# A change to a kernel

A Trainium2 kernel in Tile for eight cores. Each change is traced through the code before it is run; then its result is given, and at the end why.

## The inputs

From the reference program:

~~~python
kernel_name = 'mk_seq_postln_d1_jaxref_r4_711e97'
~~~

The reference program's inputs, by name, type and shape, before any split over the cores:

~~~text
L0_attn_x: bfloat16 [2, 2048, 256]
L0_attn_Wq: bfloat16 [256, 512]
L0_attn_Wk: bfloat16 [256, 512]
L0_attn_Wv: bfloat16 [256, 256]
L0_attn_Wo: bfloat16 [256, 256]
L0_attn_lambda_q1: bfloat16 [16]
L0_attn_lambda_k1: bfloat16 [16]
L0_attn_lambda_q2: bfloat16 [16]
L0_attn_lambda_k2: bfloat16 [16]
L0_attn_gamma: bfloat16 [256]
L0_attn_beta: bfloat16 [256]
L0_ffn_rn_g: bfloat16 [256]
L0_ffn_rn_b: bfloat16 [256]
L0_ffn_router_w: bfloat16 [8, 256]
L0_ffn_router_b: bfloat16 [8]
L0_ffn_ln_g: bfloat16 [8, 256]
L0_ffn_ln_b: bfloat16 [8, 256]
L0_ffn_w1: bfloat16 [8, 256, 1024]
L0_ffn_b1: bfloat16 [8, 1024]
L0_ffn_w2: bfloat16 [8, 1024, 256]
L0_ffn_b2: bfloat16 [8, 256]
~~~

## The kernel

This version passes the check below.

~~~python
import math
import numpy as np
import concourse.bass as bass
import concourse.tile as tile
from concourse import mybir
F32 = mybir.dt.float32
BF = mybir.dt.bfloat16
I32 = mybir.dt.int32
U32 = mybir.dt.uint32
ALU = mybir.AluOpType
ACT = mybir.ActivationFunctionType
AX = mybir.AxisListType
PSUM = bass.MemoryType.PSUM
N_CORES = 8
B, S, D, H, E, I = 2, 2048, 256, 16, 8, 1024
HD = 16
QN = 512
NB = 4
KT = 16
CH = 3
EPS = 1e-5
LAMBDA_INIT = 0.8 - 0.6 * math.exp(-0.3 * 11)
def input_shard_spec():
    return {"L0_attn_x": ("core_a", None, None)}
def kernel(tc: tile.TileContext, ins: dict, outs: list) -> None:
    nc = tc.nc
    x = ins["L0_attn_x"]
    out = outs[0]
    g = {k.replace("L0_attn_", "").replace("L0_ffn_", ""): v for k, v in ins.items()}
    mask_np = np.zeros((128, 2), np.float32)
    for p in range(128):
        mask_np[p, (p // 16) % 2] = 1.0
    mask_d = nc.inline_tensor(mask_np, name="mask_c")
    sel_np = np.zeros((E, E, 128), np.float32)
    for e in range(E):
        sel_np[e, e, :] = 1.0 / 256.0
    sel_d = nc.inline_tensor(sel_np, name="sel_c")
    ind_np = np.zeros((128, 8), np.float32)
    for p in range(128):
        ind_np[p, p // 16] = 1.0
    ind_d = nc.inline_tensor(ind_np, name="ind_c")
    iota_d = nc.inline_tensor(np.tile(np.arange(8, dtype=np.float32), (128, 1)), name="iota_c")
    from contextlib import ExitStack
    with ExitStack() as st:
        cp = st.enter_context(tc.tile_pool(name="const", bufs=1))
        wp = st.enter_context(tc.tile_pool(name="work", bufs=2))
        pp = st.enter_context(tc.tile_pool(name="probs", bufs=4))
        psb = st.enter_context(tc.tile_pool(name="psb", bufs=1, space=PSUM))
        psa = st.enter_context(tc.tile_pool(name="psa", bufs=1, space=PSUM))
        psm = st.enter_context(tc.tile_pool(name="psm", bufs=1, space=PSUM))
        early = ExitStack()
        ep = early.enter_context(tc.tile_pool(name="early", bufs=1))
        ew = early.enter_context(tc.tile_pool(name="earlyw", bufs=4))
        sp = early.enter_context(tc.tile_pool(name="slowp", bufs=2))
        bigc = [0]
        BANK = 2048
        def big(nm):
            o = bigc[0] % 2 * CH
            bigc[0] += 1
            return psb.tile([128, CH * 512], F32, name=nm, tag=f"big{o}", offset=o * BANK)
        def small(nm, nb):
            o = bigc[0] % 2 * CH
            if nb == 1:
                o += 2
            return psb.tile([128, nb * 512], F32, name=nm, tag=f"sm{o}", offset=o * BANK)
        def misc(shape, dt=F32, nm="misc"):
            return psm.tile(shape, dt, name=nm, tag="misc")
        def load_w(nm, cols, eng, pool):
            t = pool.tile([128, 2, cols], BF, name="w_" + nm)
            eng.dma_start(out=t[:], in_=g[nm][:, :].rearrange("(k p) c -> p k c", p=128))
            return t
        wk = load_w("Wk", 512, nc.scalar, ep)
        mask = cp.tile([128, 2], F32, name="mask")
        nc.scalar.dma_start(out=mask[:], in_=mask_d[:, :])
        wz = cp.tile([128, 512], BF, name="wz")
        nc.vector.memset(wz[:], 0.5)
        pid = nc.sync.partition_id()
        xg = []
        for j in range(4):
            t = ep.tile([128, 4, D], BF, name=f"xg{j}")
            off = ((pid + j) % 4) * 512
            nc.sync.dma_start(out=t[:], in_=x[0, bass.ds(off, 512), :].rearrange("(t p) d -> p t d", p=128))
            xg.append(t)
            if j == 0:
                wq = load_w("Wq", 512, nc.sync, ep)
                wv = load_w("Wv", 256, nc.sync, ep)
        identf = cp.tile([128, 128], F32, name="identf")
        nc.gpsimd.memset(identf[:], 0.0)
        nc.gpsimd.affine_select(out=identf[:], in_=identf[:], pattern=[[-1, 128]], compare_op=ALU.not_equal, fill=1.0, base=0, channel_multiplier=1)
        ident = cp.tile([128, 128], BF, name="ident")
        nc.vector.tensor_copy(out=ident[:], in_=identf[:])
        V = [cp.tile([128, 4, H, 32], BF, name=f"v{j}") for j in range(4)]
        for j in range(4):
            nc.gpsimd.memset(V[j][:], 0.0)
            nc.gpsimd.memset(V[j][:, :, :, HD:HD + 1], 1.0)
        ones = cp.tile([128, 128], BF, name="ones")
        nc.gpsimd.memset(ones[:], 1.0)
        nhalf = cp.tile([128, 2], F32, name="nhalf")
        nc.gpsimd.memset(nhalf[:], -0.5)
        econ = cp.tile([128, 1], F32, name="econ")
        nc.gpsimd.memset(econ[:], math.e)
        lam_in = cp.tile([128, 4, HD], BF, name="lam_in")
        for i, nm in enumerate(["lambda_q1", "lambda_k1", "lambda_q2", "lambda_k2"]):
            nc.sync.dma_start(out=lam_in[:, i, :], in_=g[nm][None, :].broadcast_to([128, HD]))
        ind = cp.tile([128, 8], BF, name="ind")
        nc.gpsimd.dma_start(out=ind[:], in_=ind_d[:, :])
        bet = cp.tile([128, D], BF, name="bet")
        nc.sync.dma_start(out=bet[:], in_=g["beta"][None, :].broadcast_to([128, D]))
        prm = cp.tile([32, D], BF, name="prm")
        nc.gpsimd.memset(prm[:], 0.0)
        nc.sync.dma_start(out=prm[0:8, :], in_=g["ln_g"][:, :])
        nc.sync.dma_start(out=prm[8:16, :], in_=g["ln_b"][:, :])
        nc.sync.dma_start(out=prm[16:24, :], in_=g["router_w"][:, :])
        nc.sync.dma_start(out=prm[24:25, :], in_=g["rn_g"][None, :])
        nc.sync.dma_start(out=prm[25:26, :], in_=g["rn_b"][None, :])
        gam = cp.tile([128, D], BF, name="gam")
        nc.sync.dma_start(out=gam[:], in_=g["gamma"][None, :].broadcast_to([128, D]))
        rb = cp.tile([128, E], BF, name="rb")
        nc.sync.dma_start(out=rb[:], in_=g["router_b"][None, :].broadcast_to([128, E]))
        wo = load_w("Wo", 256, nc.sync, cp)
        iota = cp.tile([128, 8], F32, name="iota")
        nc.sync.dma_start(out=iota[:], in_=iota_d[:, :])
        b1 = cp.tile([E, I], BF, name="b1")
        nc.sync.dma_start(out=b1[:], in_=g["b1"][:, :])
        sel = cp.tile([E, E, 128], BF, name="sel")
        nc.gpsimd.dma_start(out=sel[:], in_=sel_d[:, :, :])
        b2 = cp.tile([E, D], BF, name="b2")
        nc.sync.dma_start(out=b2[:], in_=g["b2"][:, :])
        w1 = []
        w2 = []
        for e in range(E):
            t = cp.tile([128, 2, I], BF, name=f"w1_{e}")
            nc.sync.dma_start(out=t[:], in_=g["w1"][e].rearrange("(k p) c -> p k c", p=128))
            w1.append(t)
        for e in range(E):
            t = cp.tile([128, 8, D], BF, name=f"w2_{e}")
            nc.sync.dma_start(out=t[:], in_=g["w2"][e].rearrange("(i p) d -> p i d", p=128))
            w2.append(t)
        xT = [ep.tile([128, 2, 512], BF, name=f"xT{j}") for j in range(4)]
        xb = cp.tile([128, NB, D], F32, name="xb")
        KTt = [[cp.tile([128, 512], BF, name=f"kt{m}_{j}") for j in range(4)] for m in range(4)]
        QZ = [cp.tile([128, 2, QN], BF, name=f"qz{m}") for m in range(4)]
        def transpose_x(j, split=False):
            ps = misc([128, 2, 512], BF, "xt_ps")
            for t in range(4):
                for k in range(2):
                    nc.tensor.transpose(ps[:, k, t * 128:(t + 1) * 128], xg[j][:, t, k * 128:(k + 1) * 128], ident[:])
            nc.vector.tensor_copy(out=xT[j][:], in_=ps[:])
        def q_mm(ps, m, c0, c1):
            for k in range(2):
                nc.tensor.matmul(ps, lhsT=wq[:, k, m * 128:(m + 1) * 128], rhs=xT[0][:, k, c0:c1], start=(k == 0), stop=(k == 1))
        def q_proj(m, c0, c1, ps):
            q_mm(ps, m, c0, c1)
            for s in range(2):
                nc.vector.tensor_scalar(out=QZ[m][:, s, c0:c1], in0=ps, scalar1=mask[:, s:s + 1], scalar2=None, op0=ALU.mult)
        def k_proj(ps, m, j, eng=None):
            for k in range(2):
                nc.tensor.matmul(ps, lhsT=wk[:, k, m * 128:(m + 1) * 128], rhs=xT[j][:, k, :], start=(k == 0), stop=(k == 1))
            if eng is None:
                nc.vector.tensor_copy(out=KTt[m][j][:], in_=ps)
            else:
                nc.scalar.copy(out=KTt[m][j][:], in_=ps)
        def v_proj(ps, j, h, act=False):
            for t in range(2):
                for k in range(2):
                    nc.tensor.matmul(ps[:, t * 256:(t + 1) * 256], lhsT=xT[j][:, k, (2 * h + t) * 128:(2 * h + t + 1) * 128], rhs=wv[:, k, :],
                                     start=(k == 0 and t == 0), stop=(k == 1), skip_group_check=True)
            dst = V[j][:, 2 * h:2 * h + 2, :, 0:HD]
            src = ps.rearrange("p (t h d) -> p t h d", t=2, h=H)
            if act:
                nc.scalar.copy(out=dst, in_=src)
            else:
                nc.vector.tensor_copy(out=dst, in_=src)
        ET = mybir.EngineType
        st.enter_context(tc.manual_schedule(engines={ET.PE, ET.Activation, ET.DVE}))
        def warm(ps, n):
            for _ in range(n):
                nc.tensor.matmul(ps, lhsT=wz[:, 0:128], rhs=wz[:], start=True, stop=True, skip_group_check=True)
        wps = psa.tile([128, 512], F32, name="acc")
        warm(wps[:], 9)
        transpose_x(0)
        k_proj(big("k0_ps")[:, 0:512], 0, 0, eng="act")
        q_proj(0, 0, 128, wps[:, 0:128])
        def startup_piece(ci, ps):
            if ci == 0:
                v_proj(ps, 0, 0)
                transpose_x(1)
            elif ci == 1:
                v_proj(ps, 0, 1)
            elif ci == 2:
                k_proj(ps, 0, 1)
                transpose_x(2)
            elif ci == 3:
                v_proj(ps, 1, 0)
            elif ci == 4:
                v_proj(ps, 1, 1)
            elif ci == 5:
                k_proj(ps, 0, 2)
                transpose_x(3)
            elif ci == 6:
                v_proj(ps, 2, 0)
            elif ci == 7:
                v_proj(ps, 2, 1)
            elif ci == 8:
                k_proj(ps, 0, 3)
            elif ci == 9:
                v_proj(ps, 3, 0)
            elif ci == 10:
                v_proj(ps, 3, 1)
            elif ci == 11:
                q_proj(0, 128, 512, ps[:, 0:384])
            elif ci == 12:
                q_proj(1, 0, 512, ps)
        nlam = cp.tile([128, 1], F32, name="nlam")
        def lam_fn():
            prod = wp.tile([128, 2, HD], F32, name="lprod")
            lsum = wp.tile([128, 2], F32, name="lsum")
            lv = lam_in[:].rearrange("p (a b) d -> p a b d", a=2)
            nc.vector.tensor_tensor(out=prod[:], in0=lv[:, :, 0, :], in1=lv[:, :, 1, :], op=ALU.mult)
            nc.vector.tensor_reduce(out=lsum[:], in_=prod[:], axis=AX.X, op=ALU.add)
            nc.scalar.activation(out=lsum[:], in_=lsum[:], func=ACT.Exp)
            nc.vector.tensor_tensor(out=nlam[:], in0=lsum[:, 1:2], in1=lsum[:, 0:1], op=ALU.subtract)
            nc.vector.tensor_scalar(out=nlam[:], in0=nlam[:], scalar1=-LAMBDA_INIT, scalar2=None, op0=ALU.add)
        prmT = cp.tile([128, 2, 32], F32, name="prmT")
        dgb = cp.tile([128, 2, E], F32, name="dgb")
        rwT = cp.tile([128, 2, E], F32, name="rwT")
        rbias = cp.tile([128, E], F32, name="rbias")
        hold = {}
        def prep_params():
            ps = misc([128, 2, 32], BF, "prm_ps")
            for k in range(2):
                nc.tensor.transpose(ps[:, k, :], prm[:, k * 128:(k + 1) * 128], ident[0:32, 0:32])
            nc.vector.tensor_copy(out=prmT[:], in_=ps[:])
            nc.vector.tensor_tensor(out=dgb[:], in0=prmT[:, :, 8:16], in1=prmT[:, :, 0:8], op=ALU.subtract)
            nc.vector.tensor_scalar(out=dgb[:], in0=dgb[:], scalar1=1.0 / 256.0, scalar2=None, op0=ALU.mult)
            for k in range(2):
                nc.vector.tensor_scalar(out=rwT[:, k, :], in0=prmT[:, k, 16:24], scalar1=prmT[:, k, 24:25], scalar2=None, op0=ALU.mult)
            for k in range(2):
                bb = wp.tile([128, 128], F32, name="rnb_b")
                nc.vector.tensor_scalar(out=bb[:], in0=ones[:], scalar1=prmT[:, k, 25:26], scalar2=None, op0=ALU.mult)
                hold["rnb", k] = bb
        def prep_params2():
            ps = misc([128, E], F32, "rb_ps")
            for k in range(2):
                nc.tensor.matmul(ps[:], lhsT=hold["rnb", k][:], rhs=prmT[:, k, 16:24], start=(k == 0), stop=(k == 1))
            nc.vector.tensor_tensor(out=rbias[:], in0=ps[:], in1=rb[:], op=ALU.add)
            for b in range(NB):
                nc.gpsimd.tensor_tensor(out=xb[:, b, :], in0=xg[0][:, b, :], in1=bet[:], op=ALU.add)
        def prep_w1a(e):
            for k in range(2):
                bb = wp.tile([128, 128], BF, name=f"dgb_b{k}")
                nc.vector.tensor_scalar(out=bb[:], in0=ones[:], scalar1=dgb[:, k, e:e + 1], scalar2=None, op0=ALU.mult)
                hold["dgb", e, k] = bb
        def prep_w1(e, h):
            ps = misc([128, 512], F32, "beta_ps")
            for k in range(2):
                bb = hold["dgb", e, k]
                nc.tensor.matmul(ps[:], lhsT=bb[:], rhs=w1[e][:, k, h * 512:(h + 1) * 512], start=(k == 0), stop=False)
            nc.tensor.matmul(ps[:], lhsT=sel[:, e, :], rhs=b1[:, h * 512:(h + 1) * 512], start=False, stop=True)
            for k in range(2):
                sl = w1[e][:, k, h * 512:(h + 1) * 512]
                nc.vector.scalar_tensor_tensor(out=sl, in0=sl, scalar=prmT[:, k, e:e + 1], in1=ps[:], op0=ALU.mult, op1=ALU.add)
        def rsqrt(v, n):
            y = wp.tile([128, n], F32, name=f"rs_o{n}")
            nc.gpsimd.tensor_tensor(out=y[:], in0=v, in1=nhalf[:, 0:n], op=ALU.pow)
            return y[:]
        def stats(src):
            s6 = wp.tile([128, 6], F32, name="bn6")
            mv = wp.tile([128, 2], F32, name="bn2")
            nc.vector.bn_stats(out=s6[:], in_=src)
            nc.vector.bn_aggr(out=mv[:], in_=s6[:])
            return mv
        asb = [cp.tile([128, D], BF, name=f"asb{b}") for b in range(NB)]
        def fin_a(b, m, acc):
            asv = wp.tile([128, 256], F32, name="asv")
            nc.vector.tensor_copy(out=asv[:], in_=acc[:, 0:256])
            hold["asv", b, m] = asv
        def fin_b(b, m):
            asv = hold.pop(("asv", b, m))
            ps = misc([128, 2, 128], F32, "den_ps")
            for s in range(2):
                nc.tensor.transpose(ps[:, s, :], asv[:, s * 128:(s + 1) * 128], identf[:])
            av4 = ps[:].rearrange("p s (h d) -> p s h d", d=32)
            rec = wp.tile([128, 2, 4], F32, name="rec")
            nc.vector.reciprocal(out=rec[:], in_=av4[:, :, :, HD])
            nc.vector.tensor_scalar(out=rec[:, 1, :], in0=rec[:, 1, :], scalar1=nlam[:, 0:1], scalar2=None, op0=ALU.mult)
            tmp = wp.tile([128, 2, 4, HD], F32, name="atmp")
            nc.vector.tensor_tensor(out=tmp[:], in0=av4[:, :, :, 0:HD], in1=rec[:].unsqueeze(3).broadcast_to([128, 2, 4, HD]), op=ALU.mult)
            nc.vector.tensor_tensor(out=asb[b][:, m * 64:(m + 1) * 64].rearrange("p (a d) -> p a d", a=4), in0=tmp[:, 0], in1=tmp[:, 1], op=ALU.add)
            if b > 0:
                nc.vector.copy_predicated(out=asb[b][:, m * 64:(m + 1) * 64], mask=flag[:].broadcast_to([128, 64]), data=aslow[b][:, m * 64:(m + 1) * 64])
        GROUPS = [(0, 1), (2,), (3,)]
        GOF = {0: (0, 0), 1: (0, 1), 2: (1, 0), 3: (2, 0)}
        xnT = [cp.tile([128, 2, 128 * len(gr)], BF, name=f"xnT{i}") for i, gr in enumerate(GROUPS)]
        comb = [cp.tile([128, E], F32, name=f"comb{b}") for b in range(NB)]
        yac = [cp.tile([128, D], F32, name=f"yac{b}") for b in range(NB)]
        yout = [cp.tile([128, D], BF, name=f"yout{b}") for b in range(NB)]
        aslow = [cp.tile([128, D], BF, name=f"aslow{b}") for b in range(NB)]
        for b in range(NB):
            nc.gpsimd.memset(aslow[b][:], 0.0)
        red = cp.tile([8, 4, 8], F32, name="red")
        flag = cp.tile([128, 1], I32, name="flag")
        LIM = (4.0 * 60.0) ** 2
        def g_sq(m, j):
            srcs = [KTt[m][j][:]] if j < 4 else [QZ[m][:, s, :] for s in range(2)]
            for i, src in enumerate(srcs):
                sq = ew.tile([128, 512], BF, name="ksq")
                nc.gpsimd.tensor_tensor(out=sq[:], in0=src, in1=src, op=ALU.mult)
                hold["sq", m, j, i] = sq
        def g_sq2(m, j):
            ps = misc([8, 512], F32, "sq_ps")
            n = 1 if j < 4 else 2
            for i in range(n):
                nc.tensor.matmul(ps[:], lhsT=ind[:], rhs=hold["sq", m, j, i][:], start=(i == 0), stop=(i == n - 1))
            nc.vector.tensor_reduce(out=red[:, m, j:j + 1], in_=ps[:], axis=AX.X, op=ALU.max)
        def g_flag():
            bd = wp.tile([8, 4], F32, name="g_bd")
            nc.vector.tensor_reduce(out=bd[:], in_=red[:, :, 0:4], axis=AX.X, op=ALU.max)
            nc.vector.tensor_tensor(out=bd[:], in0=bd[:], in1=red[:, :, 4], op=ALU.mult)
            nc.vector.tensor_scalar(out=bd[:], in0=bd[:], scalar1=LIM, scalar2=None, op0=ALU.is_le)
            ok = wp.tile([8, 1], F32, name="g_ok")
            nc.vector.tensor_reduce(out=ok[:], in_=bd[:], axis=AX.X, op=ALU.min)
            nc.vector.tensor_scalar(out=ok[:], in0=ok[:], scalar1=-1.0, scalar2=1.0, op0=ALU.mult, op1=ALU.add)
            un = wp.tile([8, 128], BF, name="g_un")
            nc.vector.tensor_scalar(out=un[:], in0=ones[0:8, :], scalar1=ok[:, 0:1], scalar2=None, op0=ALU.mult)
            ps = misc([128, 1], F32, "fl_ps")
            nc.tensor.matmul(ps[:], lhsT=un[:], rhs=ones[0:8, 0:1], start=True, stop=True)
            nc.vector.tensor_copy(out=flag[:], in_=ps[:])
        def slow_head(ps, pt, b, m, hh, s, t0):
            rows = slice(32 * hh, 32 * hh + 32)
            h = m * 4 + hh
            qs = QZ[m][rows, s, b * 128:(b + 1) * 128]
            mx = sp.tile([128, 4], F32, name="sl_mx")
            for j in range(4):
                nc.tensor.matmul(ps[:, 0:512], lhsT=qs, rhs=KTt[m][j][rows, :], start=True, stop=True)
                nc.vector.tensor_reduce(out=mx[:, j:j + 1], in_=ps[:, 0:512], axis=AX.X, op=ALU.max)
            nm = sp.tile([128, 1], F32, name="sl_nm")
            nc.vector.tensor_reduce(out=nm[:], in_=mx[:], axis=AX.X, op=ALU.max)
            nc.vector.tensor_scalar(out=nm[:], in0=nm[:], scalar1=-0.25, scalar2=None, op0=ALU.mult)
            o = ps[:, 1024:1024 + 32]
            for j in range(4):
                nc.tensor.matmul(ps[:, 0:512], lhsT=qs, rhs=KTt[m][j][rows, :], start=True, stop=True)
                p = sp.tile([128, 512], BF, name="sl_p")
                nc.scalar.activation(out=p[:], in_=ps[:, 0:512], func=ACT.Exp, scale=0.25, bias=nm[:, 0:1])
                for t in range(4):
                    nc.tensor.transpose(pt[:, t * 128:(t + 1) * 128], p[:, t * 128:(t + 1) * 128], ident[:])
                pT = sp.tile([128, 512], BF, name="sl_pT")
                nc.vector.tensor_copy(out=pT[:], in_=pt[:])
                for t in range(4):
                    nc.tensor.matmul(o, lhsT=pT[:, t * 128:(t + 1) * 128], rhs=V[j][:, t, h, :], start=(j == 0 and t == 0), stop=(j == 3 and t == 3))
            r = sp.tile([128, 1], F32, name="sl_r")
            nc.vector.reciprocal(out=r[:], in_=ps[:, 1024 + HD:1024 + HD + 1])
            if s == 0:
                nc.vector.tensor_scalar(out=t0[:], in0=ps[:, 1024:1024 + HD], scalar1=r[:, 0:1], scalar2=None, op0=ALU.mult)
            else:
                nc.vector.tensor_scalar(out=r[:], in0=r[:], scalar1=nlam[:, 0:1], scalar2=None, op0=ALU.mult)
                nc.vector.scalar_tensor_tensor(out=aslow[b][:, h * HD:(h + 1) * HD], in0=ps[:, 1024:1024 + HD], scalar=r[:, 0:1], in1=t0[:],
                                               op0=ALU.mult, op1=ALU.add)
        def g_if():
            fv = nc.values_load(flag[0:1, 0:1], engines=[ET.PE, ET.Activation, ET.DVE])
            ps = big("sl_ps")
            pt = misc([128, 512], BF, "sl_pt")
            with tc.If(fv > 0):
                for b in range(NB):
                    for m in range(4):
                        for hh in range(4):
                            t0 = sp.tile([128, HD], F32, name="sl_t0")
                            for s in range(2):
                                slow_head(ps, pt, b, m, hh, s, t0)
        T = {}
        def p0(b):
            if b == 0:
                nc.vector.copy_predicated(out=asb[b][:], mask=flag[:].broadcast_to([128, D]), data=aslow[b][:])
            ps = misc([128, 2, 128], BF, "at_ps")
            for k in range(2):
                nc.tensor.transpose(ps[:, k, :], asb[b][:, k * 128:(k + 1) * 128], ident[:])
            aT = wp.tile([128, 2, 128], BF, name="aT")
            nc.vector.tensor_copy(out=aT[:], in_=ps[:])
            T[b] = [aT]
        def p1(b):
            aT, = T[b]
            ps = misc([128, D], F32, "wo_ps")
            for k in range(2):
                nc.tensor.matmul(ps[:], lhsT=aT[:, k, :], rhs=wo[:, k, :], start=(k == 0), stop=(k == 1))
            mv = stats(ps[:])
            ve = wp.tile([128, 1], F32, name="ve")
            nc.vector.tensor_scalar(out=ve[:], in0=mv[:, 1:2], scalar1=EPS, scalar2=None, op0=ALU.add)
            r = rsqrt(ve[:], 1)
            t = wp.tile([128, D], F32, name="ln_t")
            nc.vector.scalar_tensor_tensor(out=t[:], in0=ps[:], scalar=mv[:, 0:1], in1=gam[:], op0=ALU.subtract, op1=ALU.mult)
            y = wp.tile([128, D], F32, name="ln_y")
            nc.vector.scalar_tensor_tensor(out=y[:], in0=t[:], scalar=r, in1=xb[:, b, :], op0=ALU.mult, op1=ALU.add)
            mv = stats(y[:])
            vv = wp.tile([128, 2], F32, name="vv")
            nc.vector.tensor_scalar(out=vv[:, 0:1], in0=mv[:, 1:2], scalar1=1.0 + EPS, scalar2=EPS * EPS, op0=ALU.mult, op1=ALU.add)
            nc.vector.tensor_scalar(out=vv[:, 1:2], in0=mv[:, 1:2], scalar1=EPS, scalar2=None, op0=ALU.add)
            r = rsqrt(vv[:], 2)
            xn = wp.tile([128, D], F32, name="xn")
            nc.vector.tensor_scalar(out=xn[:], in0=y[:], scalar1=mv[:, 0:1], scalar2=r[:, 0:1], op0=ALU.subtract, op1=ALU.mult)
            hid = wp.tile([128, D], F32, name="hid")
            nc.gpsimd.tensor_scalar(out=hid[:], in0=y[:], scalar1=mv[:, 0:1], scalar2=r[:, 1:2], op0=ALU.subtract, op1=ALU.mult)
            T[b] = [xn, hid]
        def p2(b):
            xn, hid = T[b]
            gi, go = GOF[b]
            ps = misc([128, 2, 128], F32, "xn_ps")
            for k in range(2):
                nc.tensor.transpose(ps[:, k, :], xn[:, k * 128:(k + 1) * 128], identf[:])
            nc.vector.tensor_scalar(out=xnT[gi][:, :, go * 128:(go + 1) * 128], in0=ps[:], scalar1=1.0, scalar2=None, op0=ALU.add)
            xnf = wp.tile([128, 2, 128], F32, name="xnf")
            nc.vector.tensor_copy(out=xnf[:], in_=ps[:])
            T[b] = [xnf, hid]
        def p3(b):
            xnf, hid = T[b]
            ps = misc([128, E], F32, "lg_ps")
            for k in range(2):
                nc.tensor.matmul(ps[:], lhsT=xnf[:, k, :], rhs=rwT[:, k, :], start=(k == 0), stop=(k == 1))
            lg = wp.tile([128, E], F32, name="lg")
            nc.vector.tensor_tensor(out=lg[:], in0=ps[:], in1=rbias[:], op=ALU.add)
            mx = wp.tile([128, 8], F32, name="mx")
            nc.vector.max(out=mx[:], in_=lg[:])
            ww = wp.tile([128, 2], F32, name="ww")
            nc.vector.tensor_tensor(out=ww[:, 1:2], in0=mx[:, 1:2], in1=mx[:, 0:1], op=ALU.subtract)
            nc.gpsimd.tensor_tensor(out=ww[:, 1:2], in0=econ[:], in1=ww[:, 1:2], op=ALU.pow)
            ix = wp.tile([128, 8], U32, name="ix")
            nc.vector.max_index(out=ix[:], in_max=mx[:], in_values=lg[:])
            ixf = wp.tile([128, 8], F32, name="ixf")
            nc.vector.tensor_copy(out=ixf[:], in_=ix[:])
            T[b] = [hid, ww, ixf]
        def p4(b):
            hid, ww, ixf = T[b]
            nc.vector.tensor_scalar(out=ww[:, 0:1], in0=ww[:, 1:2], scalar1=1.0, scalar2=None, op0=ALU.add)
            nc.vector.reciprocal(out=ww[:, 0:1], in_=ww[:, 0:1])
            nc.vector.tensor_tensor(out=ww[:, 1:2], in0=ww[:, 1:2], in1=ww[:, 0:1], op=ALU.mult)
            c2 = wp.tile([128, 8], F32, name="c2")
            nc.vector.tensor_scalar(out=comb[b][:], in0=iota[:], scalar1=ixf[:, 0:1], scalar2=ww[:, 0:1], op0=ALU.is_equal, op1=ALU.mult)
            nc.vector.tensor_scalar(out=c2[:], in0=iota[:], scalar1=ixf[:, 1:2], scalar2=ww[:, 1:2], op0=ALU.is_equal, op1=ALU.mult)
            nc.vector.tensor_tensor(out=comb[b][:], in0=comb[b][:], in1=c2[:], op=ALU.add)
            cb = wp.tile([128, E], BF, name="cb")
            nc.vector.tensor_copy(out=cb[:], in_=comb[b][:])
            T[b] = [hid, cb]
        def p5(b):
            hid, cb = T[b]
            ps = misc([E, 128], BF, "ct_ps")
            nc.tensor.transpose(ps[:], cb[:], ident[:])
            cT = wp.tile([E, 128], BF, name="cT")
            nc.vector.tensor_copy(out=cT[:], in_=ps[:])
            T[b] = [hid, cT]
        def p6(b):
            hid, cT = T[b]
            ps = misc([128, D], F32, "b2_ps")
            nc.tensor.matmul(ps[:], lhsT=cT[:], rhs=b2[:], start=True, stop=True)
            nc.vector.tensor_tensor(out=yac[b][:], in0=ps[:], in1=hid[:], op=ALU.add)
        POST = [(p0, 0), (p1, 0), (p2, 4), (p3, 5), (p4, 6), (p5, 7), (p6, 7)]
        hg = {}
        def g1(gi, c0):
            w = 128 * len(GROUPS[gi])
            per = CH * 512 // w
            pb = 512 // w
            c1 = min(64, c0 + per)
            if gi == 0 and c0 == 0:
                early.close()
                hg["pool"] = st.enter_context(tc.tile_pool(name="hgp", bufs=1))
                hg[0] = hg["pool"].tile([128, 64, 256], BF, name="hG", tag="hG")
            if gi == 1 and c0 == 0:
                hg[1] = hg[2] = hg["pool"].tile([128, 64, 256], BF, name="hG2", tag="hG")
            G = hg[gi][:, :, 0:256] if gi == 0 else hg[gi][:].rearrange("p c (u t) -> p (c u) t", u=2)[:, (gi - 1) * 64:gi * 64, :]
            ps = big("g1_ps")
            for c in range(c0, c1):
                e, i = divmod(c, 8)
                for k in range(2):
                    nc.tensor.matmul(ps[:, (c - c0) * w:(c - c0 + 1) * w], lhsT=w1[e][:, k, i * 128:(i + 1) * 128],
                                     rhs=xnT[gi][:, k, :], start=(k == 0 and (c - c0) % pb == 0), stop=(k == 1), skip_group_check=True)
            nc.scalar.activation(out=G[:, c0:c1, :].rearrange("p c t -> p (c t)"), in_=ps[:, 0:(c1 - c0) * w], func=ACT.Gelu)
            return c1
        def g1_all(gi):
            c = 0
            while c < 64:
                c = g1(gi, c)
        g2ps = {}
        def g2(b, e, half, alt=False):
            gi, go = GOF[b]
            G = hg[gi]
            if half == 0:
                g2ps[b, e] = psa.tile([128, 512], F32, name="acc")[:, 0:D] if alt else misc([128, D], F32, "g2_ps")[:]
            ps = g2ps[b, e]
            for i in range(4 * half, 4 * half + 4):
                c = e * 8 + i
                lh = G[:, c, go * 128:(go + 1) * 128] if gi == 0 else G[:].rearrange("p c (u t) -> p (c u) t", u=2)[:, (gi - 1) * 64 + c, :]
                nc.tensor.matmul(ps, lhsT=lh, rhs=w2[e][:, i, :], start=(i == 0), stop=(i == 7))
            if half == 1:
                nc.vector.scalar_tensor_tensor(out=yac[b][:], in0=ps, scalar=comb[b][:, e:e + 1], in1=yac[b][:], op0=ALU.mult, op1=ALU.add)
        from concourse.kernels.custom_comms.mesh import tile_mesh_allgather_device
        of = out[:, :, :].rearrange("n s d -> (n s) d").rearrange("(r b p) d -> p r b d", p=128, b=NB)
        def final(b):
            mv = stats(yac[b][:])
            ve = wp.tile([128, 1], F32, name="ve2")
            nc.vector.tensor_scalar(out=ve[:], in0=mv[:, 1:2], scalar1=EPS, scalar2=None, op0=ALU.add)
            r = rsqrt(ve[:], 1)
            nc.vector.tensor_scalar(out=yout[b][:], in0=yac[b][:], scalar1=mv[:, 0:1], scalar2=r, op0=ALU.subtract, op1=ALU.mult)
            ev = cp.tile([128, N_CORES, D], BF, name="every", tag="every")
            tile_mesh_allgather_device(tc, ev[:], yout[b][:], "R p f -> S p R f", replica_groups=[list(range(N_CORES))])
            nc.sync.dma_start(out=of[:, :, b, :], in_=ev[:])
        banks = [(b, m, kp, hh) for b in range(NB) for m in range(4) for kp in range(KT // 2) for hh in range(4)]
        NST = 32
        chunks = [banks[i:i + 2] for i in range(0, NST, 2)] + [banks[i:i + CH] for i in range(NST, len(banks), CH)]
        accs = {}
        def qk(ci):
            st2 = ci * 2 < NST
            ps = small("s_ps", 2) if st2 else big("s_ps")
            pc = None
            if st2:
                pc = small("pc_ps", 1)
                bigc[0] += 1
            for r in range(2):
                for j, (b, m, kp, hh) in enumerate(chunks[ci]):
                    kt = 2 * kp + r
                    rows = slice(32 * hh, 32 * hh + 32)
                    nc.tensor.matmul(ps[:, j * 512 + r * 256:j * 512 + r * 256 + 256],
                                     lhsT=KTt[m][kt // 4][rows, (kt % 4) * 128:(kt % 4 + 1) * 128],
                                     rhs=QZ[m][rows, :, b * 128:(b + 1) * 128], start=True, stop=True, skip_group_check=True)
            if st2:
                startup_piece(ci, pc[:])
            return ps
        def exp(ci, ps):
            n = len(chunks[ci]) * 512
            p = pp.tile([128, CH * 512], BF, name="p_sb")
            nc.scalar.activation(out=p[:, 0:n], in_=ps[:, 0:n], func=ACT.Exp, scale=0.25)
            return p
        def av(ci, p):
            segs = []
            for j, (b, m, kp, hh) in enumerate(chunks[ci]):
                if not segs or segs[-1][0][1:3] != (b, m):
                    segs.append([])
                segs[-1].append((j, b, m, kp, hh))
            for seg in segs:
                av_seg(ci, p, seg)
        def av_seg(ci, p, seg):
            for r in range(2):
                for j, b, m, kp, hh in seg:
                    if (b, m) not in accs:
                        accs[(b, m)] = psa.tile([128, 512], F32, name="acc")
                    kt = 2 * kp + r
                    o = j * 512 + r * 256
                    nc.tensor.matmul(accs[(b, m)][32 * hh:32 * hh + 32, 0:256], lhsT=V[kt // 4][:, kt % 4, m * 4 + hh, :],
                                     rhs=p[:, o:o + 256], start=(kt == 0), stop=(kt == KT - 1), skip_group_check=True)
            for j, b, m, kp, hh in seg:
                if kp == KT // 2 - 1 and hh == 3:
                    fin_a(b, m, accs[(b, m)])
                    at(ci + 2, fin_b, b, m)
        work = {}
        def at(ci, fn, *a):
            work.setdefault(ci, []).append((fn, a))
        def k_late(m, j):
            k_proj(misc([128, 512], F32, "k_ps")[:], m, j)
        def q_late(m):
            q_proj(m, 0, 512, misc([128, 512], F32, "q_ps")[:])
        n0 = NST // 2
        used = set()
        def cof(bank):
            return bank // 2 if bank < NST else n0 + (bank - NST) // CH
        def job(t, *fns):
            while t in used:
                t += 1
            used.add(t)
            for f in fns:
                at(t, *f)
            return t
        for b in range(NB):
            for m in range(4):
                used.add(cof(b * 128 + m * 32 + 31) + 2)
        at(12, lam_fn)
        t = 8
        for m in range(1, 4):
            if m > 1:
                t = job(t + 1, (q_late, m))
            for j in range(4):
                t = job(t + 1, (k_late, m, j))
        t = job(t + 1, (prep_params,))
        t = job(t + 1, (prep_params2,))
        for i in range(20):
            t = job(t + 1, (g_sq2, i // 5, i % 5))
            at(t - 3, g_sq, i // 5, i % 5)
        t = job(t + 2, (g_flag,))
        at(t + 2, g_if)
        def post(b, t):
            t = job(t, (p0, b))
            t = job(t + 1, (p1, b))
            t = job(t + 4, (p2, b))
            t2 = job(t + 1, (p3, b))
            at(t2 + 1, p4, b)
            t3 = job(t2 + 2, (p5, b))
            t3 = job(t3 + 1, (p6, b))
            return t, t3
        fin = [cof(b * 128 + 127) + 3 for b in range(NB)]
        post(0, max(t + 3, fin[0]))
        tw = t + 3
        for e in range(E):
            at(tw, prep_w1a, e)
            for h in range(2):
                tw = job(tw + 1, (prep_w1, e, h))
        g1t, t = post(1, fin[1])
        g1t = max(g1t, tw) + 1
        pre = {g1t: [(g1_all, (0,))]}
        t = max(t, g1t) + 1
        for e in range(E):
            for bb in range(2):
                t = job(t, (g2, bb, e, 0), (g2, bb, e, 1)) + 2
        at(t, final, 0)
        at(t + 2, final, 1)
        post(2, fin[2])
        n = len(chunks)
        pend = []
        s_ps = qk(0)
        for ci in range(n):
            p = exp(ci, s_ps)
            pend.append((ci, p))
            if ci in pre:
                av(*pend.pop(0))
                for fn, a in pre[ci]:
                    fn(*a)
            if ci + 1 < n:
                s_ps = qk(ci + 1)
            if len(pend) > 1:
                av(*pend.pop(0))
            if ci in work:
                for fn, a in work.pop(ci):
                    fn(*a)
        L = NB - 1
        c = g1(1, 0)
        for pr in pend:
            av(*pr)
        c = g1(1, c)
        while work:
            for fn, a in work.pop(min(work)):
                fn(*a)
        p0(L)
        c = g1(1, c)
        p1(L)
        while c < 64:
            c = g1(1, c)
        g2(2, 0, 0, alt=True)
        g2(2, 0, 1)
        g2(2, 1, 0)
        g2(2, 1, 1)
        p2(L)
        c = g1(2, 0)
        p3(L)
        p4(L)
        c = g1(2, c)
        g2(2, 2, 0, alt=True)
        g2(2, 2, 1)
        p5(L)
        g2(2, 3, 0, alt=True)
        g2(2, 3, 1)
        p6(L)
        jobs = [(2, e) for e in range(4, E)] + [(L, e) for e in range(E)]
        i = 0
        while jobs or c < 64:
            if c < 64:
                c = g1(2, c)
            for _ in range(2):
                if jobs and (jobs[0][0] == 2 or jobs[0][1] * 8 + 8 <= c - 12 or c == 64):
                    b, e = jobs.pop(0)
                    g2(b, e, 0, alt=i % 2 == 1)
                    g2(b, e, 1)
                    i += 1
                    if (b, e) == (2, E - 1):
                        final(2)
        final(L)
~~~

## The check

Each version is built for the chip and then run in the instruction-level simulator with its race detector on. The run must end, and the outputs must be finite and agree with the reference within bounds. A version can fail by a data race, a semaphore race, a deadlock, NaN or inf, wrong values, a read of memory that it has not written, or a refusal by the build. The simulator fills memory that was never written with NaN and refuses most reads of bytes that still belong to an earlier tile. Tile gives a tile its slot at its first write; tiles of one tag take their slots in the order in which the code first writes them, while other ready work may be reordered; a deadlock over slots is found when the kernel is built. The race detector takes semaphore waits and drains, with what follows from them, as order. Queue order serves between TensorE's matmuls and transposes, except in the row-tile case below; on another engine it does not order a compute instruction's write after an earlier compute instruction's read, whatever the distance. It also counts as data races, when nothing orders them, two engines on one PSUM bank and 32-partition quadrant, reads included; two matmuls from different row tiles of one tiling mode into one bank and quadrant; and two Pool instructions in which different Q7 cores both read or both write the same 16 partitions, the cores being counted from each operand's start partition. A wait on an engine's compute instruction covers its earlier compute instructions. Most reads of SBUF or PSUM bytes last written under another tensor's name are refused, padding included.

## Change 1, to the kernel above

~~~diff
--- before.py
+++ after.py
@@ -46,13 +46,13 @@
         wp = st.enter_context(tc.tile_pool(name="work", bufs=2))
         pp = st.enter_context(tc.tile_pool(name="probs", bufs=4))
         psb = st.enter_context(tc.tile_pool(name="psb", bufs=1, space=PSUM))
-        psa = st.enter_context(tc.tile_pool(name="psa", bufs=1, space=PSUM))
-        psm = st.enter_context(tc.tile_pool(name="psm", bufs=1, space=PSUM))
+        psm = st.enter_context(tc.tile_pool(name="psm", bufs=2, space=PSUM))
         early = ExitStack()
         ep = early.enter_context(tc.tile_pool(name="early", bufs=1))
         ew = early.enter_context(tc.tile_pool(name="earlyw", bufs=4))
         sp = early.enter_context(tc.tile_pool(name="slowp", bufs=2))
         bigc = [0]
+        pcc = [0]
         BANK = 2048
         def big(nm):
             o = bigc[0] % 2 * CH
@@ -60,11 +60,17 @@
             return psb.tile([128, CH * 512], F32, name=nm, tag=f"big{o}", offset=o * BANK)
         def small(nm, nb):
             o = bigc[0] % 2 * CH
-            if nb == 1:
-                o += 2
+            bigc[0] += 1
             return psb.tile([128, nb * 512], F32, name=nm, tag=f"sm{o}", offset=o * BANK)
+        def piece():
+            pcc[0] += 1
+            if pcc[0] % 2 and pcc[0] < 40:
+                return psb.tile([128, 512], F32, name="pc", tag="pc5", offset=5 * BANK)[:]
+            return misc([128, 512], F32, "pcm")[:]
         def misc(shape, dt=F32, nm="misc"):
             return psm.tile(shape, dt, name=nm, tag="misc")
+        def acct():
+            return psm.tile([128, 512], F32, name="acc", tag="misc")
         def load_w(nm, cols, eng, pool):
             t = pool.tile([128, 2, cols], BF, name="w_" + nm)
             eng.dma_start(out=t[:], in_=g[nm][:, :].rearrange("(k p) c -> p k c", p=128))
@@ -176,41 +182,11 @@
         def warm(ps, n):
             for _ in range(n):
                 nc.tensor.matmul(ps, lhsT=wz[:, 0:128], rhs=wz[:], start=True, stop=True, skip_group_check=True)
-        wps = psa.tile([128, 512], F32, name="acc")
+        wps = acct()
         warm(wps[:], 9)
         transpose_x(0)
         k_proj(big("k0_ps")[:, 0:512], 0, 0, eng="act")
-        q_proj(0, 0, 128, wps[:, 0:128])
-        def startup_piece(ci, ps):
-            if ci == 0:
-                v_proj(ps, 0, 0)
-                transpose_x(1)
-            elif ci == 1:
-                v_proj(ps, 0, 1)
-            elif ci == 2:
-                k_proj(ps, 0, 1)
-                transpose_x(2)
-            elif ci == 3:
-                v_proj(ps, 1, 0)
-            elif ci == 4:
-                v_proj(ps, 1, 1)
-            elif ci == 5:
-                k_proj(ps, 0, 2)
-                transpose_x(3)
-            elif ci == 6:
-                v_proj(ps, 2, 0)
-            elif ci == 7:
-                v_proj(ps, 2, 1)
-            elif ci == 8:
-                k_proj(ps, 0, 3)
-            elif ci == 9:
-                v_proj(ps, 3, 0)
-            elif ci == 10:
-                v_proj(ps, 3, 1)
-            elif ci == 11:
-                q_proj(0, 128, 512, ps[:, 0:384])
-            elif ci == 12:
-                q_proj(1, 0, 512, ps)
+        q_proj(0, 0, 256, wps[:, 0:256])
         nlam = cp.tile([128, 1], F32, name="nlam")
         def lam_fn():
             prod = wp.tile([128, 2, HD], F32, name="lprod")
@@ -360,7 +336,7 @@
             fv = nc.values_load(flag[0:1, 0:1], engines=[ET.PE, ET.Activation, ET.DVE])
             ps = big("sl_ps")
             pt = misc([128, 512], BF, "sl_pt")
-            with tc.If(fv > 0):
+            with tc.If(fv > 0, preferred_fallthrough_block=False):
                 for b in range(NB):
                     for m in range(4):
                         for hh in range(4):
@@ -482,7 +458,7 @@
             gi, go = GOF[b]
             G = hg[gi]
             if half == 0:
-                g2ps[b, e] = psa.tile([128, 512], F32, name="acc")[:, 0:D] if alt else misc([128, D], F32, "g2_ps")[:]
+                g2ps[b, e] = acct()[:, 0:D] if alt else misc([128, D], F32, "g2_ps")[:]
             ps = g2ps[b, e]
             for i in range(4 * half, 4 * half + 4):
                 c = e * 8 + i
@@ -501,17 +477,14 @@
             ev = cp.tile([128, N_CORES, D], BF, name="every", tag="every")
             tile_mesh_allgather_device(tc, ev[:], yout[b][:], "R p f -> S p R f", replica_groups=[list(range(N_CORES))])
             nc.sync.dma_start(out=of[:, :, b, :], in_=ev[:])
-        banks = [(b, m, kp, hh) for b in range(NB) for m in range(4) for kp in range(KT // 2) for hh in range(4)]
-        NST = 32
+        banks = [(b, 0, kp, hh) for kp in range(KT // 2) for b in range(2) for hh in range(4)]
+        banks += [(b, m, kp, hh) for b in range(NB) for m in range(4) if m > 0 or b > 1 for kp in range(KT // 2) for hh in range(4)]
+        NST = 64
         chunks = [banks[i:i + 2] for i in range(0, NST, 2)] + [banks[i:i + CH] for i in range(NST, len(banks), CH)]
         accs = {}
         def qk(ci):
             st2 = ci * 2 < NST
             ps = small("s_ps", 2) if st2 else big("s_ps")
-            pc = None
-            if st2:
-                pc = small("pc_ps", 1)
-                bigc[0] += 1
             for r in range(2):
                 for j, (b, m, kp, hh) in enumerate(chunks[ci]):
                     kt = 2 * kp + r
@@ -519,8 +492,6 @@
                     nc.tensor.matmul(ps[:, j * 512 + r * 256:j * 512 + r * 256 + 256],
                                      lhsT=KTt[m][kt // 4][rows, (kt % 4) * 128:(kt % 4 + 1) * 128],
                                      rhs=QZ[m][rows, :, b * 128:(b + 1) * 128], start=True, stop=True, skip_group_check=True)
-            if st2:
-                startup_piece(ci, pc[:])
             return ps
         def exp(ci, ps):
             n = len(chunks[ci]) * 512
@@ -539,7 +510,7 @@
             for r in range(2):
                 for j, b, m, kp, hh in seg:
                     if (b, m) not in accs:
-                        accs[(b, m)] = psa.tile([128, 512], F32, name="acc")
+                        accs[(b, m)] = psb.tile([128, 512], F32, name="accx", tag="accx", offset=2 * BANK) if (b, m) == (1, 0) else acct()
                     kt = 2 * kp + r
                     o = j * 512 + r * 256
                     nc.tensor.matmul(accs[(b, m)][32 * hh:32 * hh + 32, 0:256], lhsT=V[kt // 4][:, kt % 4, m * 4 + hh, :],
@@ -552,13 +523,19 @@
         def at(ci, fn, *a):
             work.setdefault(ci, []).append((fn, a))
         def k_late(m, j):
-            k_proj(misc([128, 512], F32, "k_ps")[:], m, j)
+            k_proj(piece(), m, j)
         def q_late(m):
-            q_proj(m, 0, 512, misc([128, 512], F32, "q_ps")[:])
+            q_proj(m, 0, 512, piece())
+        def q_rest():
+            q_proj(0, 256, 512, piece()[:, 0:256])
+        def v_late(j, h):
+            v_proj(piece(), j, h)
         n0 = NST // 2
         used = set()
         def cof(bank):
             return bank // 2 if bank < NST else n0 + (bank - NST) // CH
+        def lastc(b, m):
+            return cof(max(i for i, k in enumerate(banks) if k[:2] == (b, m)))
         def job(t, *fns):
             while t in used:
                 t += 1
@@ -568,14 +545,16 @@
             return t
         for b in range(NB):
             for m in range(4):
-                used.add(cof(b * 128 + m * 32 + 31) + 2)
-        at(12, lam_fn)
-        t = 8
-        for m in range(1, 4):
-            if m > 1:
-                t = job(t + 1, (q_late, m))
-            for j in range(4):
-                t = job(t + 1, (k_late, m, j))
+                used.add(lastc(b, m) + 1)
+                used.add(lastc(b, m) + 2)
+        plan = [(0, v_late, 0, 0), (1, transpose_x, 1), (2, v_late, 0, 1), (3, k_late, 0, 1), (4, q_late, 1), (5, transpose_x, 2),
+                (6, v_late, 1, 0), (7, k_late, 1, 0), (8, v_late, 1, 1), (9, k_late, 0, 2), (10, k_late, 1, 1), (11, transpose_x, 3),
+                (12, k_late, 1, 2), (13, v_late, 2, 0), (14, lam_fn), (15, v_late, 2, 1), (16, k_late, 0, 3), (17, k_late, 1, 3), (18, q_rest),
+                (19, v_late, 3, 0), (20, q_late, 2), (21, k_late, 2, 0), (22, v_late, 3, 1), (23, k_late, 2, 1), (24, k_late, 2, 2),
+                (25, k_late, 2, 3), (26, q_late, 3), (27, k_late, 3, 0), (28, k_late, 3, 1), (29, k_late, 3, 2), (30, k_late, 3, 3)]
+        for pl in plan:
+            at(pl[0], *pl[1:])
+        t = 33
         t = job(t + 1, (prep_params,))
         t = job(t + 1, (prep_params2,))
         for i in range(20):
@@ -592,7 +571,7 @@
             t3 = job(t2 + 2, (p5, b))
             t3 = job(t3 + 1, (p6, b))
             return t, t3
-        fin = [cof(b * 128 + 127) + 3 for b in range(NB)]
+        fin = [lastc(b, 3) + 3 for b in range(NB)]
         post(0, max(t + 3, fin[0]))
         tw = t + 3
         for e in range(E):
~~~

### Trace

1. The hunks in order.
 - Pools: `psa` goes, and `psm` becomes `bufs=2`.
 - Tiles: `small` loses its third-bank case and now increments `bigc`. `piece()` gives tag `pc5` at bank 5, or `misc`. `acct()` gives tag `misc`.
 - Startup: `wps` comes from `acct()`, `q_proj` covers columns 0:256, and `startup_piece` goes.
 - `tc.If` gains a keyword, and the alternate tile of `g2` comes from `acct()`.
 - Order: `banks` interleaves b=0 and b=1 for m=0, and NST becomes 64. `qk` drops `pc`.
 - Accumulators: (1,0) gets `accx` at bank 2, the others `acct()`.
 - Jobs: `k_late`, `q_late`, `q_rest` and `v_late` take `piece()`. `lastc`, `plan` and `fin` set the times.

2. PSUM space. `psb` spans banks 0 to 5: `big0` is 0-2, `big3` is 3-5, `sm0` is 0-1, `sm3` is 3-4, `accx` is 2 and `pc5` is 5. `psm` needs two banks. The sum is 8, all that the Trainium skill's PSUM page gives per partition. The space fits.

3. Can the shared `misc` tag starve? One slot may be held by an open accumulator while the other serves short tiles. `g_if` asks for one `misc` tile, `pt`, beside an open accumulator: two in all. `sl_ps` is in `psb`. At a change of accumulator, `fin_a` of the old one stands before the first matmul of the new one, and the short tiles before it have their readers earlier in the code. In the tail, `g2` holds at most one tile at a time. This closes, provided that a slot is taken from those free, as the slot allocator is described.

4. Operands of the first trips. `q_proj(0, 0, 256, ...)` writes `QZ[0]` for b=0 and b=1, all that the m=0 chunks read. Matmuls of kp use kt = 2kp and 2kp+1.
 - `KTt[0][1]` is first read by chunk 8, issued as `qk(8)` in trip 7. `k_late(0,1)` is work of trip 3, after `transpose_x(1)` in trip 1.
 - `KTt[0][2]`: chunk 16, trip 15; written in trip 9, with `xT[2]` from trip 5.
 - `KTt[0][3]`: chunk 24, trip 23; written in trip 16, with `xT[3]` from trip 11.
 Keys are written before they are read.

5. V. `av(c)` runs in trip c+1. `V[0]` t=0,1: read in trip 1, written in trip 0. kp=1: read in trip 5, written in 2. kp=2: 9 against 6. kp=3: 13 against 8. kp=4: 17 against 13. kp=5: 21 against 15. kp=6: 25 against 19. kp=7: 29 against 22. For m=1, `qk(32)` is issued in trip 31, with `q_late(1)` in trip 4 and the last `k_late(1,3)` in trip 17. `q_rest` in trip 18 precedes b=2. These close.

6. `pc5` against `big3`. The plan has 8 `v_late`, 15 `k_late`, 3 `q_late` and 1 `q_rest`: 27 pieces, the last in trip 30. So `pcc < 40` holds throughout and `pc5` ends by trip 30. The first tile over bank 5 is the first odd-parity `big`. `bigc` is 1 after `big("k0_ps")`, so `qk(ci)` sees `bigc` = ci+1. `qk(0)` takes `sm3`, `qk(1)` takes `sm0`, `qk(31)` sees 32 and takes `sm0`. `qk(32)` sees 33 and takes `big3`, in trip 31. Every `pc5` user is earlier in the code. Closed.

7. `accx` at bank 2, the start. `k0_ps` occupied banks 0-2 and is read by the ScalarE copy before the loop. The first b=1 banks are indices 4,5 in chunk 2, so `accx` is first written by `av(2)` in trip 3. During the 32 small chunks nothing else covers bank 2. Closed for the beginning.

8. `accx`, the end. Which instruction uses it last, and is that before the next tile over bank 2? The last (1,0) entries are indices 62 and 63, (1,0,7,2) and (1,0,7,3), which form chunk 31. Their matmuls, and the `fin_a(1, 0, ...)` that reads `accx`, are in `av(31)`. The loop reads:
 `p = exp(ci, s_ps)`, `pend.append((ci, p))`, `s_ps = qk(ci + 1)`, then `if len(pend) > 1: av(*pend.pop(0))`.
 Trip 31: exp(31), qk(32), av(30). Trip 32: exp(32), qk(33), then av(31).

9. `qk(33)` sees `bigc` = 34, so o = 0 and it asks for `big0`, banks 0, 1 and 2. Chunk 33 has three entries, and j=2 writes columns 1024 to 1535, which is bank 2 itself. That tile is first written before the last four matmuls into `accx` and before the `tensor_copy` in `fin_a`. Does some line move `av(31)` forward? Only `if ci in pre` does, and `pre` holds just `g1t`, which is set after the post jobs of b=1, far later. So nothing moves it.

10. Could the scheduler reorder? The line `tc.manual_schedule(engines={ET.PE, ET.Activation, ET.DVE})` keeps TensorE in code order. So the first matmul of `qk(33)` waits for `accx` to be released. The release needs the matmuls of `av(31)`, which stand behind `qk(33)` on the same queue, and the DVE copy that depends on them. That is a closed circle.

11. Does the earlier transition have the same pattern? For `sm0` to `big0`, `exp(31)` in trip 31 precedes `qk(33)` in trip 32. For `sm3` to `big3`, `exp(30)` precedes `qk(32)`. Only `accx` outlives the code position of its successor.

12. Remaining places. `fin_b(0,0)` is in trip 31 and `fin_b(1,0)` in trip 33, each with one `misc` tile. `preferred_fallthrough_block=False` is a keyword whose definition is not in the printed lines; no verdict rests on it. The alternate `g2` tiles in the tail are finished before the next is opened.

13. Weighing. The circle between `big0` of chunk 33 and `accx` depends only on code order and is met on every schedule. If the overlap of the two offsets were not guarded by release, bank 2 would be overwritten mid-accumulation, giving a foreign read or wrong values instead. Slots are released only after all accessors, so the forecast is a deadlock over PSUM slots, found at build.

Verdict before the run: it deadlocks (chance of passing: 5 in 100).

### Result

The version deadlocked.

~~~text
concourse.bass_interp.DeadlockException: Deadlock detected!
Tile ksq_982 (needed by I-983, InstTensorTensor from kernel.py::284) is waiting for a slot of tag 'ksq' (without tag= or offset=, a tile's tag is its name) of pool 'earlyw' (bufs=4); all of that tag's slots are held by ksq_878, ksq_917, ksq_942, ksq_962.
Tile s_ps_849 (needed by I-850, InstMatmult from kernel.py::492) is waiting for a slot of tag 'big0' of pool 'psb' (bufs=1); live tiles on the bytes of that tag's free slots: accx_378.
If the tiles on a line above must be live at the same time, raise bufs= for their tag or give some of them another tag.
If tiles on the same bytes must be live at the same time, give one of them other bytes, for example with offset= or a larger ring window.
Core 0, ins I-851, InstMatmult from kernel.py::492 deadlocked waiting for instruction I-850, InstMatmult from kernel.py::492 to start in instruction I-851
Core 0, ins I-852, InstMatmult from kernel.py::492 deadlocked waiting for instruction I-851, InstMatmult from kernel.py::492 to start in instruction I-852
Core 0, ins I-854, InstMatmult from kernel.py::492 deadlocked waiting for instruction I-852, InstMatmult from kernels/tile_own_4
~~~

## Trying a fix

Steps 8 to 10 found it: s_ps_849 is chunk 33's tile on 'big0', accx_378 the (1,0) accumulator. Two more small chunks put `av(31)` first. The same early finish makes `fin_b(1, 0)` read `flag` in trip 33, unwritten before `g_flag`; block 1's selection belongs in `p0`.

~~~diff
--- before.py
+++ after.py
@@ -264,5 +264,5 @@
             nc.vector.tensor_tensor(out=tmp[:], in0=av4[:, :, :, 0:HD], in1=rec[:].unsqueeze(3).broadcast_to([128, 2, 4, HD]), op=ALU.mult)
             nc.vector.tensor_tensor(out=asb[b][:, m * 64:(m + 1) * 64].rearrange("p (a d) -> p a d", a=4), in0=tmp[:, 0], in1=tmp[:, 1], op=ALU.add)
-            if b > 0:
+            if b > 1:
                 nc.vector.copy_predicated(out=asb[b][:, m * 64:(m + 1) * 64], mask=flag[:].broadcast_to([128, 64]), data=aslow[b][:, m * 64:(m + 1) * 64])
         GROUPS = [(0, 1), (2,), (3,)]
@@ -346,5 +346,5 @@
         T = {}
         def p0(b):
-            if b == 0:
+            if b < 2:
                 nc.vector.copy_predicated(out=asb[b][:], mask=flag[:].broadcast_to([128, D]), data=aslow[b][:])
             ps = misc([128, 2, 128], BF, "at_ps")
@@ -480,5 +480,5 @@
         banks = [(b, 0, kp, hh) for kp in range(KT // 2) for b in range(2) for hh in range(4)]
         banks += [(b, m, kp, hh) for b in range(NB) for m in range(4) if m > 0 or b > 1 for kp in range(KT // 2) for hh in range(4)]
-        NST = 64
+        NST = 68
         chunks = [banks[i:i + 2] for i in range(0, NST, 2)] + [banks[i:i + CH] for i in range(NST, len(banks), CH)]
         accs = {}
~~~

With NST 68 the first `big0` is `qk(35)` in trip 34, after `av(31)` in trip 32; `big3` starts in trip 33, and the total stays 182 chunks. `g_flag` falls in trip 61, `g_if` in 63 and `p0(1)` in 99, so block 1 selects after both. `fin_b` of blocks 2 and 3 is later still. The shifted job times and the shared `misc` slots are the remaining risk, as is a fault hidden behind the deadlock. Chance of passing: 82 in 100.

The patched version passed the check.

The run confirms that the build completes and the three edits pass the check together; none was tested alone and nothing ran on a chip. The patch cures the fault, adds no wait beyond need, and keeps `accx`. It gives up large tiles for two chunks and moves block 1's selection to `p0`. In the forecast, "the first `big0` is `qk(35)`" holds only inside the loop: `k0_ps` takes `big0` earlier. No further place needs mending.

## Why change 1 failed

Two rules decide it. A tile waits while a live tile holds its bytes, as the message shows, and `manual_schedule` keeps TensorE in code order. The fault over `flag` is a separate one and did not stop this build: memory must be written before it is read, as the check demands, and the build stopped before that could show. Earlier, the pool `psa` kept accumulators off the score banks, and block 1's first `fin_b` came after `g_flag`. The `ksq` line is likely a consequence of the stalled TensorE.

On a chip. The build stops while the instructions are being ordered, so no program exists and nothing reaches a chip.

The trace in hindsight. Steps 8 to 10 decided it, and they hold.

Step 3 rested on an assumption about slot choice and step 12 left the `tc.If` keyword open. The patched version keeps both the two-slot `misc` tag and the keyword, and passes, which settles them for the check.

Step 12 placed `fin_b(1,0)` in trip 33 but looked only at its `misc` tile. With `if b > 0` it also reads `flag`, whose only writer, `g_flag`, runs in trip 61 with NST = 68. The deadlock hid this second fault. The patched version mends it, but no run tested it alone.

To carry over. When an accumulator is moved onto bytes shared with alternating score tiles, find the trip of its last matmul and copy, and check that no other tile over those bytes is first written in the code between the accumulator's first write and that copy, given that `qk(ci + 1)` precedes the delayed `av`. A tile whose last use comes before the accumulator's first write, like `k0_ps`, does no harm. When reordering makes a block finish earlier, check every operand of its finishing step, not just its slots.
